# A change to a kernel

A Trainium2 kernel in raw Bass. Each change is traced through the code before it is run; then its result is given, and at the end why.

## The inputs

From the reference program:

~~~python
kernel_name = 'mk_xattn_ffn_d1_seqx_r4_ad2f57'
~~~

The reference program's inputs, by name, type and shape:

~~~text
x: float32 [4, 512, 512]
ctx_2048: float32 [4, 512, 512]
L0_xattn_Wq: float32 [512, 512]
L0_xattn_bq: float32 [512]
L0_xattn_Wkv: float32 [512, 1024]
L0_xattn_bkv: float32 [1024]
L0_xattn_Wp: float32 [512, 512]
L0_xattn_bp: float32 [512]
L0_ffn_router_w: float32 [32, 512]
L0_ffn_expert_bias: float32 [32]
L0_ffn_gate_w: float32 [32, 256, 512]
L0_ffn_up_w: float32 [32, 256, 512]
L0_ffn_down_w: float32 [32, 512, 256]
L0_ffn_shared_gate_w: float32 [256, 512]
L0_ffn_shared_up_w: float32 [256, 512]
L0_ffn_shared_down_w: float32 [512, 256]
~~~

## The kernel

This version passes the check below. Parts that the changes do not touch are left out, as marked.

~~~python
import math
from contextlib import ExitStack
import concourse.bass as bass
from concourse import mybir
F32 = mybir.dt.float32
BF16 = mybir.dt.bfloat16
I32 = mybir.dt.int32
U32 = mybir.dt.uint32
I8 = mybir.dt.int8
U8 = mybir.dt.uint8
U16 = mybir.dt.uint16
ACT = mybir.ActivationFunctionType
ALU = mybir.AluOpType
AX = mybir.AxisListType
P = 128
ROUND = 1.5 * 2.0 ** 23
def attention_and_experts(nc, x, ctx_in, wq, wkv, wp, biases, bv, router, ebias, moe_w, out):
    T, D = x.shape
    TK = ctx_in.shape[0]
    DC = D // P
    HD = 32
    H = D // HD
    TT = T // P
    KT = TK // P
    GK = KT // DC
    E = router.shape[1] // DC
    I = D // 2
# ... lines 28 to 39 stand in the diff
    LATE = TT - EARLY
    QSCALE = 1.0 / math.sqrt(HD)
    LN255 = math.log(255.0)
    EPS = 1e-5
    PAIR = 2 * H
    acc_dram = nc.dram_tensor("acc_dram", (T + P, D), F32, kind="Internal").ap()
    xn2_dram = nc.dram_tensor("xn2_dram", (T, D + E), F32, kind="Internal").ap()
    with ExitStack() as es:
        def sb(name, shape, dt):
            return es.enter_context(nc.sbuf_tensor(name, shape, dt))
        psS = [es.enter_context(nc.psum_tensor(f"psS{c}", [P, HALF], F32)) for c in range(2)]
        psAV = [es.enter_context(nc.psum_tensor(f"psAV{c}", [P, D], F32)) for c in range(2)]
        psT = es.enter_context(nc.psum_tensor("psT", [P, D], F32))
        psP = es.enter_context(nc.psum_tensor("psP", [P, D], F32))
# ... lines 54 to 56 left out
        ones3 = sb("ones3", [3, P], BF16)
        bias3 = sb("bias3", [3, 3 * D], BF16)
        logits = sb("logits", [P, TT, E], F32)
        neghalf = sb("neghalf", [P, 1], F32)
        upper = sb("upper", [P, P], BF16)
        onesb = sb("onesb", [P, P], BF16)
        ebias_sb = sb("ebias_sb", [P, E], F32)
        count = sb("count", [P, P], F32)
# ... lines 65 to 70 stand in the diff
        def cut(words, dt=F32):
            a = mem[:, at[0]:at[0] + words]
            at[0] += words
            assert at[0] <= WORDS, at[0]
            return a if dt == F32 else a.bitcast(dt)
        kT = cut(H * TK // 2, BF16).rearrange("p (h k) -> p h k", h=H)
# ... lines 77 to 85 left out
        xt = cut(D)
        xr = cut(D)
        xn = cut(D)
        xnT = cut(D).rearrange("p (c t) -> p c t", c=DC)
        qst = cut(H * P // 2, BF16).rearrange("p (h j d) -> p h j d", h=H, j=4)
        q8 = cut(D // 4, I8)
        bst = [cut(6) for _ in range(2)]
# ... lines 93 to 99 stand in the diff
        M = cut(2 * NS)
        NB = cut(NS)
        phase_start = at[0]
        ct = [cut(D) for _ in range(4)]
# ... lines 104 to 124 left out
        x1 = cut(D)
        xn2 = cut(D)
# ... lines 127 to 148 left out
        MU = 4
        shared_w = cut(EW)
        ring = cut(RING * EW)
        xg = [cut(D + E) for _ in range(MU)]
        x1g = [cut(D) for _ in range(MU)]
# ... lines 154 to 157 left out
        xT = [cut(D).rearrange("p (c t) -> p c t", c=DC) for _ in range(2)]
# ... lines 159 to 175 left out
        bankT = psT[:]
# ... lines 177 to 182 left out
        def sem(name):
            return es.enter_context(nc.semaphore(name))
        attn_done = sem("attn_done")
        attn_ev = sem("attn_ev")
        attn_mm = sem("attn_mm")
        attn_tr = sem("attn_tr")
        av_done = sem("av_done")
# ... lines 190 to 194 left out
        bias_ready = sem("bias_ready")
# ... lines 196 to 201 left out
        gu_mm = sem("gu_mm")
# ... lines 203 to 216 left out
        logits_cp = sem("logits_cp")
        passed = sem("passed")
        probs_ready = sem("probs_ready")
        q8_ready = sem("q8_ready")
        q_amax = sem("q_amax")
        q_factor = sem("q_factor")
        q_recip = sem("q_recip")
        q_scale = sem("q_scale")
        q_spread = sem("q_spread")
        query_ev = sem("query_ev")
        query_mm = sem("query_mm")
        query_tr = sem("query_tr")
# ... lines 229 to 238 left out
        router_ev = sem("router_ev")
        router_mm = sem("router_mm")
        router_tr = sem("router_tr")
        rz_ready = sem("rz_ready")
        silu_ready = sem("silu_ready")
        tokens_tr = sem("tokens_tr")
# ... lines 245 to 260 left out
        x1_ready = sem("x1_ready")
        x1_stored = sem("x1_stored")
        xT_ready = sem("xT_ready")
        x_again = sem("x_again")
        x_in = sem("x_in")
        xn2_ready = sem("xn2_ready")
        xn2_stored = sem("xn2_stored")
        xn_ready = sem("xn_ready")
        y_ready = sem("y_ready")
# ... lines 270 to 280 left out
        share_kept = sem("share_kept")
# ... lines 282 to 290 left out
        context_in = [sem(f"context_in_{i}") for i in range(4)]
        half_max = [sem(f"half_max_{i}") for i in range(2)]
# ... lines 293 to 299 stand in the diff
        own_in = [sem(f"own_in_{i}") for i in range(MU)]
# ... lines 301 to 307 stand in the diff
        def due(value):
            return not isinstance(value, int) or value > 0
        def apart(eng, value):
            if not isinstance(value, int):
                eng.sem_inc(passed, 1)
        def there(t):
            return not isinstance(t, int) or 0 <= t < TT
        block = es.enter_context(nc.Block())
        def bc(ap, n):
            return ap.unsqueeze(2).to_broadcast([P, ap.shape[1], n])
        def hv(ap):
            return ap.rearrange("p (h d) -> p h d", h=H)
        def pe_query(pe, t, stage):
            if not there(t):
# ... lines 322 to 329 stand in the diff
                    pe.wait_ge(attn_ev, t - 2)
                for c in range(DC):
                    last = nc.tensor.transpose(psT[:, c * P:(c + 1) * P], xn[:, c * P:(c + 1) * P], ident[:])
                last.then_inc(query_tr, 1)
            else:
                c = stage - 1
                if c == 0:
# ... lines 337 to 344 stand in the diff
                    last.then_inc(query_mm, 1)
        def pe_finish(pe, t, stage, bank):
            if not there(t):
                return
            if stage == 0:
                pe.wait_ge(attn_done, t + 1)
                pe.wait_ge(query_ev, t + 3 if not isinstance(t, int) else min(t + 3, TT))
                for c in range(DC):
                    last = nc.tensor.transpose(psT[:, c * P:(c + 1) * P], an[:, c * P:(c + 1) * P], ident[:])
                last.then_inc(attn_tr, 1)
            else:
                c = stage - 1
                if c == 0:
                    pe.wait_ge(attn_ev, t + 1)
                    nc.tensor.matmul(bank[:], ones3[:], bias3[:, 2 * D:3 * D], start=True, stop=False)
                last = nc.tensor.matmul(bank[:], anT[:, c, :], wp_sb[:, c, :], start=False, stop=(c == DC - 1))
                if c == DC - 1:
                    last.then_inc(attn_mm, 1)
        def pe_route(pe, t, stage):
            if not there(t):
# ... lines 365 to 377 stand in the diff
                last.then_inc(router_mm, 1)
        def pe_step(pe, tt, l):
            n, p, h = PAIR * tt + l, l // H, l % H
            t = 2 * tt + p
            def scores(c):
                if due(n):
                    pe.wait_ge(half_max[c], n)
# ... lines 385 to 389 left out
            if there(t):
                if h == 0:
                    pe.wait_ge(queries_moved[p], 16 * (tt + 1))
                scores(0)
            if not isinstance(n, int) or 0 <= n - LAG < TT * H:
                ho, slot, bank = (h - LAG) % H, (l - LAG) % NS, psAV[p if h >= LAG else 1 - p]
                pe.wait_ge(probs_ready, n - LAG + 1)
                if ho == 0 and due(t - 1):
                    pe.wait_ge(x1_ready, t - 1)
                for b in range(KT):
# ... lines 400 to 430 stand in the diff
                    act.wait_ge(attn_mm, t - 1)
# ... lines 432 to 437 stand in the diff
                nc.scalar.activation(p8[slot], S[slot], ACT.Exp, bias=NB[:, slot:slot + 1],
                                         scale=sq[p][:, h:h + 1], accum_out=Z[p][:, h:h + 1]).then_inc(exp_done, 1)
# ... lines 440 to 492 stand in the diff
                nc.vector.reciprocal(rz, Z[1 - p]).then_inc(rz_ready, 1)
                if due(t):
                    dve.wait_ge(rz_ready, t)
# ... lines 496 to 583 stand in the diff
            if h == 2 and there(t - 1):
                if due(t - 1):
# ... lines 586 to 592 stand in the diff
                sp.dma_start(rows(xn2_dram, t - 2)[:, 0:D], xn2).then_inc(xn2_stored, 16)
            if there(t):
                slot, use = l % NS, (PAIR // NS) * tt + l // NS
                sp.wait_ge(exp_done, n + 1)
                apart(sp, n + 1)
                if due(n - NS + 1):
                    sp.wait_ge(probs_ready, n - NS + 1)
                    apart(sp, n - NS + 1)
                sp.dma_start_transpose(pT[slot].rearrange("p (j q) -> p j q", q=P),
                                           p8[slot].bitcast(U16)).then_inc(probs_moved[slot], 16)
            if h == 11 and there(t + 1):
                sp.wait_ge(q_spread, t + 2)
                apart(sp, t + 2)
                if due(H * t):
# ... lines 607 to 613 stand in the diff
                sp.dma_start(rows(acc_dram, t - 1), x1).then_inc(x1_stored, 16)
        def pairs(eng, step):
            for l in range(PAIR):
                step(eng, 0, l)
            with eng.Fori(1, TT // 2 - 1) as tt:
                for l in range(PAIR):
                    step(eng, tt, l)
            for l in range(PAIR):
# ... lines 622 to 666 left out
        def pe_down(pe, k, o, w):
            pe.wait_ge(hT_ready, k + 1)
            if due(k - 1):
                pe.wait_ge(y_ready, k - 1)
            for c in range(I // P):
                last = nc.tensor.matmul(bankY[o], hT[o][:, c, :], w(DC * 2 * I + c * D, D),
                                        start=(c == 0), stop=(c == I // P - 1))
            last.then_inc(down_mm, 1)
        def act_tokens(act, k, o):
            act.wait_ge(tokens_tr, k + 1)
            if due(k - 1):
                act.wait_ge(gu_mm, k - 1)
            nc.scalar.activation(xT[o].rearrange("p c t -> p (c t)"), bankT, ACT.Copy).then_inc(xT_ready, 1)
# ... lines 680 to 772 left out
        def dve_early(dve):
# ... lines 774 to 920 left out
            v_.scalar_tensor_tensor(to_sb, pad_of, part[:, 1:2], slotf_pad, ALU.mult, ALU.add).then_inc(rows_ready, 1)
            early_out(10)
            dve.wait_ge(r_totals, 3)
            v_.tensor_scalar(te_sb, bankX[:, E + P:E + P + NT], E - 1.0, None, ALU.min).then_inc(te_ready, 1)
            early_out(11)
        def sp_early(sp):
# ... lines 927 to 949 stand in the diff
            sp.wait_ge(listed, TOP)
            for s in range(FREE_RING, RING):
                sp.dma_start(ring[:, s * EW:(s + 1) * EW], moe_w[s, :, :]).then_inc(expert_in[s], 16)
            for s in range(RING):
                sp.wait_ge(expert_in[s], 16)
                sp.sem_inc(expert_there, 1)
            sp.wait_ge(r_extra, 2)
            for e in range(RING, E):
# ... lines 958 to 961 left out
                sp.dma_start(ring[:, s * EW:(s + 1) * EW], moe_w[e, :, :]).then_inc(expert_in[s], 16)
# ... lines 963 to 967 left out
        def sp_late(sp):
            extra = sp.value_load(extra_sb[0:1, 0:1], min_val=0, max_val=E // 2)
            end = extra * 2 + (EARLY + SURE)
# ... lines 971 to 986 left out
        def later(kk, l):
            return not isinstance(kk, int) or MU * kk + l > EARLY
# ... lines 989 to 1002 left out
        def pool_gather(pool, kk, l):
            k = MU * kk + l
            pool.wait_ge(tokens_tr, k - MU + 1)
            apart(pool, k)
            if not isinstance(kk, int) or kk > FIRST:
                pool.wait_ge(share_kept, k - MU - EARLY + 1)
                apart(pool, k)
            nc.gpsimd.tensor_copy(gidx[l], column(from_sb, k - EARLY)).then_inc(gidx_ready, 1)
            pool.wait_ge(gidx_ready, k - EARLY + 1)
            apart(pool, k)
            nc.gpsimd.indirect_dma_start(out=xg[l], out_offset=None, in_=xn2_dram,
# ... lines 1014 to 1019 stand in the diff
            nc.gpsimd.tensor_copy(sidx[o], column(to_sb, k - EARLY)).then_inc(sidx_ready, 1)
            pool.wait_ge(sidx_ready, k - EARLY + 1)
            apart(pool, k)
            if later(kk, l):
                pool.wait_ge(added, 16 * (k - EARLY))
                apart(pool, k)
            pool.wait_ge(y_ready, k + 1)
# ... lines 1027 to 1038 stand in the diff
            pool.wait_ge(share_stored, 16)
            for l in range(MU):
                pool_gather(pool, FIRST, l)
            pool.wait_ge(rows_ready, 2)
            for o in range(2):
                pool.wait_ge(y_stored[o], 16 * EARLY // 2)
            routed(pool, pool_step_routed, pool_tail)
        def expert_of(eng, k):
            return eng.value_load(column(te_sb[0:1, :], k - EARLY), min_val=0, max_val=E - 1)
        def weights_of(e):
            return lambda at0, n: ring[:, bass.ds((e % RING) * EW + at0, n)]
        def pe_gathered(pe, kk, l):
            pe.wait_ge(tokens_in[l], 16 * (kk - FIRST + 1))
            pe.wait_ge(xT_ready, MU * kk + l)
            for c in range(DC):
                last = nc.tensor.transpose(bankT[:, c * P:(c + 1) * P], xg[l][:, c * P:(c + 1) * P], ident[:])
            last.then_inc(tokens_tr, 1)
        def pe_routed(pe, kk, l):
# ... lines 1057 to 1071 stand in the diff
                    pe.wait_ge(late_in, 16 * LATE)
                pe.wait_ge(xT_ready, end + 1 + m)
# ... lines 1074 to 1079 stand in the diff
                    late_tokens(m + 1)
# ... lines 1081 to 1087 stand in the diff
            pe_down(pe, end + (LATE - 1), (LATE - 1) % 2, shared_weights)
        def act_routed(act, kk, l):
            k, o, b = MU * kk + l, l % 2, (l - 1) % 2
            if not later(kk, l):
                act_tokens(act, k, o)
            act_tokens(act, k + 1, b)
            if later(kk, l):
# ... lines 1095 to 1104 stand in the diff
        def dve_routed_out(dve, k, o):
            dve.wait_ge(down_mm, k + 1)
            if isinstance(k, int) and k < EARLY + 2:
                dve.wait_ge(y_stored[o], 16 * EARLY // 2)
            else:
                dve.wait_ge(added, 16 * (k - EARLY - 1))
            nc.vector.tensor_scalar(y[o], bankY[o], kept[o], None, ALU.mult).then_inc(y_ready, 1)
        def dve_routed(dve, kk, l):
# ... lines 1113 to 1117 left out
            dve.wait_ge(tokens_tr, k + 1)
            if later(kk, l - 1):
                dve.wait_ge(y_ready, k - 1)
            nc.vector.tensor_copy(kept[o], xg[l][:, bass.ds(e + D, 1)]).then_inc(share_kept, 1)
            dve_hid(dve, k, o)
            if later(kk, l):
                dve.wait_ge(share_kept, k - EARLY)
                dve_routed_out(dve, k - 1, b)
        def dve_late(dve, end):
            def late_out(m):
                dve.wait_ge(down_mm, end + m + 1)
                dve.wait_ge(own_again, 16 * LATE)
                if m >= 2:
                    dve.wait_ge(out_stored[m % 2], 16 * (m // 2))
                nc.vector.tensor_tensor(y[m % 2], bankY[m % 2], x1g[m], ALU.add).then_inc(y_ready, 1)
            for m in range(LATE):
                dve_gate(dve, end + m, m % 2)
                dve_hid(dve, end + m, m % 2)
# ... lines 1136 to 1141 stand in the diff
        @block.sync
        def _(sp):
            sp.dma_start(bias_sb, biases).then_inc(bias_in, 16)
            sp.dma_start(ct[0], rows(ctx_in, 0)).then_inc(context_in[0], 16)
            wkv_chunks = wkv.rearrange("(c p) n -> p c n", p=P)
            sp.dma_start(wkv_sb[:, :, 0:D], wkv_chunks[:, :, 0:D]).then_inc(w_k, 16)
            for r in range(1, 4):
                sp.dma_start(ct[r], rows(ctx_in, r)).then_inc(context_in[r], 16)
# ... lines 1150 to 1166 left out
            def keys(g, prefetch):
                for r in range(4):
                    i = 4 * g + r
                    if prefetch:
                        sp.wait_ge(c_tr, i + 1)
                        apart(sp, i + 1)
                        nxt = ctx_in[bass.ds((i + 4) * P, P), :] if not isinstance(i, int) else rows(ctx_in, i + 4)
                        sp.dma_start(ct[r], nxt).then_inc(context_in[r], 16)
                    sp.wait_ge(k_low, i + 1)
                    apart(sp, i + 1)
                    dst = kT[:, :, bass.ds(i * P, P)] if not isinstance(i, int) else kT[:, :, i * P:(i + 1) * P]
                    sp.dma_start_transpose(dst, kst[r % 2].rearrange("p h j d -> p (h j d)")).then_inc(keys_moved[r % 2], 16)
            keys(0, True)
            with sp.Fori(1, GK - 1) as g:
# ... lines 1181 to 1186 stand in the diff
            sp.dma_start_transpose(qT[0], qst.rearrange("p h j d -> p (h j d)")).then_inc(queries_moved[0], 16)
            for b in range(2):
# ... lines 1189 to 1193 left out
            sp.wait_ge(xn2_stored, 16 * TT)
# ... lines 1195 to 1197 left out
        @block.gpsimd
        def _(pool):
# ... lines 1200 to 1205 stand in the diff
            pool.wait_ge(constants_ready, 5)
            nc.gpsimd.affine_select(out=ident[:], in_=ident[:], compare_op=ALU.not_equal, fill=1.0, base=0,
                                        pattern=[[-1, P]], channel_multiplier=1).then_inc(constants_ready, 1)
            pool.wait_ge(constants_ready, 6)
# ... lines 1210 to 1215 stand in the diff
                if m == 0:
# ... lines 1217 to 1225 stand in the diff
            pool.wait_ge(v_cp, KT // 2)
            pool.wait_ge(v_cp_dve, KT // 2)
# ... lines 1228 to 1231 left out
        def _(act):
# ... lines 1233 to 1254 left out
            def parts(g, r):
# ... lines 1256 to 1260 left out
                nc.scalar.activation(kst[r % 2][:, :, 0, :], hv(ks[r % 2]), ACT.Copy).then_inc(k_high, 1)
                act.wait_ge(k_rest, i + 1)
                nc.scalar.activation(kst[r % 2][:, :, 1, :], hv(kr), ACT.Copy).then_inc(k_mid, 1)
# ... lines 1264 to 1266 left out
            act.wait_ge(query_tr, 1)
            nc.scalar.activation(xnT.rearrange("p c t -> p (c t)"), psT[:], ACT.Copy).then_inc(query_ev, 1)
            for m in range(DC // 2, DC):
                act.wait_ge(v8_ready, m + 1)
                nc.scalar.activation(vTb[:, m, :], vT8[:, m, :], ACT.Copy).then_inc(v_whole_act, 1)
            for b in range(0, KT, 2):
                act.wait_ge(v_tr, b + 1)
# ... lines 1274 to 1279 stand in the diff
        @block.vector
        def _(dve):
            def keys(g):
                for r in range(4):
# ... lines 1284 to 1286 left out
                    nc.vector.tensor_reduce(kamax, hv(ps), AX.X, ALU.max, apply_absolute_value=True).then_inc(k_amax, 1)
                    dve.wait_ge(k_amax, i + 1)
                    nc.vector.tensor_scalar(ksc, kamax, 1.0 / 127.0, 1e-8, ALU.mult, ALU.max).then_inc(k_scale, 1)
                    dve.wait_ge(k_scale, i + 1)
                    nc.vector.reciprocal(krc, ksc).then_inc(k_recip, 1)
                    dve.wait_ge(k_recip, i + 1)
                    nc.vector.tensor_tensor(hv(k8), hv(ps), bc(krc, HD), ALU.mult).then_inc(k_whole, 1)
# ... lines 1294 to 1315 left out
            for j in (1, 0, 2):
                whole = bias_sb[:, j * D:(j + 1) * D]
                for r in range(3):
                    part = bias_rows[:, r, j * D:(j + 1) * D]
                    nc.vector.tensor_copy(part, whole).then_inc(bias_split if r == 2 else bias_part, 1)
                    if r < 2:
                        parts += 1
                        dve.wait_ge(bias_part, parts)
                        nc.vector.tensor_tensor(whole, whole, part, ALU.subtract).then_inc(bias_part, 1)
# ... lines 1325 to 1334 stand in the diff
            dve.wait_ge(v_scale, 1)
            nc.vector.reciprocal(rv, sv).then_inc(v_recip, 1)
# ... lines 1337 to 1343 stand in the diff
            dve.wait_ge(v_cp, KT // 2)
            pairs(dve, dve_step)
# ... lines 1346 to 1348 left out
        def _(pe):
# ... lines 1350 to 1424 left out
    D = x.shape[-1]
# ... lines 1426 to 1452 left out
~~~

## The check

Each version is built for the chip and then run in the instruction-level simulator with its race detector on. The run must end, and the outputs must be finite and agree with the reference within bounds. A version can fail by a data race, a semaphore race, a deadlock, NaN or inf, wrong values, a read of memory that it has not written, or a refusal by the build. The simulator fills memory that was never written with NaN and refuses most reads of bytes that still belong to an earlier tile.

## Change 1, to the kernel above

~~~diff
--- before.py
+++ after.py
@@ -28,12 +28,13 @@
     TOP = 4
     EW = moe_w.shape[2]
     HALF = TK // 2
-    LAG = 5
-    QT = 4
+    LAG = 6
+    BEHIND = 2
+    OUT_AT = (9, 11, 13, 14)
     NS = 4
     SURE = T * TOP // P
     RT = SURE + E
-    NT = RT + 4
+    NT = RT + 6
     RING = 8
     FREE_RING = 5
     EARLY = 12
@@ -65,6 +66,7 @@
         count_i = sb("count_i", [P, P], I32)
         part = sb("part", [P, 2], F32)
         part_i = sb("part_i", [P, 2], I32)
+        ln255 = sb("ln255", [P, 1], F32)
         WORDS = 50900
         mem = sb("mem", [P, WORDS], F32)
         at = [0]
@@ -93,7 +95,8 @@
         mv = [cut(2) for _ in range(2)]
         ve = [cut(1) for _ in range(2)]
         rstd = [cut(1) for _ in range(2)]
-        amax, rq, rc, rz = cut(H), cut(H), cut(H), cut(H)
+        shift = [cut(4)[:, 0:1] for _ in range(2)]
+        amax, rc, rz = cut(H), cut(H), cut(H)
         sq = [cut(H) for _ in range(2)]
         nsq = [cut(H) for _ in range(2)]
         Z = [cut(H) for _ in range(2)]
@@ -293,7 +296,7 @@
         keys_moved = [sem(f"keys_moved_{i}") for i in range(2)]
         ln_ag = [sem(f"ln_ag_{i}") for i in range(2)]
         ln_bn = [sem(f"ln_bn_{i}") for i in range(2)]
-        ln_var = [sem(f"ln_var_{i}") for i in range(2)]
+        ln_root = [sem(f"ln_root_{i}") for i in range(2)]
         out_stored = [sem(f"out_stored_{i}") for i in range(2)]
         expert_in = [sem(f"expert_in_{i}") for i in range(RING)]
         added = sem("added")
@@ -301,7 +304,8 @@
         residual_in = [sem(f"residual_in_{i}") for i in range(MU)]
         probs_moved = [sem(f"probs_moved_{i}") for i in range(NS)]
         queries_moved = [sem(f"queries_moved_{i}") for i in range(2)]
-        rstd_ready = [sem(f"rstd_ready_{i}") for i in range(2)]
+        minus_ready = sem("minus_ready")
+        ln255_ready = sem("ln255_ready")
         scores_made = [sem(f"scores_made_{i}") for i in range(2)]
         tokens_in = [sem(f"tokens_in_{i}") for i in range(4)]
         y_stored = [sem(f"y_stored_{i}") for i in range(2)]
@@ -322,8 +326,8 @@
                 return
             if stage == 0:
                 pe.wait_ge(xn_ready, t + 1)
-                if due(t - 2):
-                    pe.wait_ge(router_ev, t - 2)
+                if due(t - 3):
+                    pe.wait_ge(router_ev, t - 3)
                 if due(t):
                     pe.wait_ge(query_ev, t)
                 if due(t - 2):
@@ -337,8 +341,8 @@
                     pe.wait_ge(query_ev, t + 1)
                     if due(t):
                         pe.wait_ge(q8_ready, t)
-                    if due(t - 2):
-                        pe.wait_ge(logits_cp, t - 2)
+                    if due(t - 3):
+                        pe.wait_ge(logits_cp, t - 3)
                     nc.tensor.matmul(psP[:], ones3[:], bias3[:, 0:D], start=True, stop=False)
                 last = nc.tensor.matmul(psP[:], xnT[:, c, :], wq_sb[:, c, :], start=False, stop=(c == DC - 1))
                 if c == DC - 1:
@@ -365,13 +369,13 @@
                 return
             if stage == 0:
                 pe.wait_ge(xn2_ready, t + 1)
-                pe.wait_ge(attn_ev, t + 1)
+                pe.wait_ge(attn_ev, t + 2 if not isinstance(t, int) else min(t + 2, TT))
                 for c in range(DC):
                     last = nc.tensor.transpose(psT[:, c * P:(c + 1) * P], xn2[:, c * P:(c + 1) * P], ident[:])
                 last.then_inc(router_tr, 1)
             else:
                 pe.wait_ge(router_ev, t + 1)
-                pe.wait_ge(q8_ready, t + 3 if not isinstance(t, int) else min(t + 3, TT))
+                pe.wait_ge(q8_ready, t + 4 if not isinstance(t, int) else min(t + 4, TT))
                 for c in range(DC):
                     last = nc.tensor.matmul(psP[:, 0:E], xn2T[:, c, :], router_sb[:, c, :],
                                             start=(c == 0), stop=(c == DC - 1))
@@ -400,31 +404,31 @@
                     last = nc.tensor.matmul(bank[:, ho * HD:(ho + 1) * HD], pb[slot][:, b // 2, b % 2, :],
                                             v[:, b, ho * HD:(ho + 1) * HD], start=(b == 0), stop=(b == KT - 1))
                 last.then_inc(av_done, 1)
-            if h == 2:
-                pe_route(pe, t - 2, 0)
-            if h == 4:
-                pe_route(pe, t - 2, 1)
-            if h == QT:
-                pe_query(pe, t + 1, 0)
-            if 6 <= h < 6 + DC:
-                pe_query(pe, t + 1, h - 5)
-            if h == 7:
-                pe_finish(pe, t - 1, 0, None)
-            if 10 <= h < 10 + DC:
-                pe_finish(pe, t - 1, h - 9, psAV[1 - p])
             if there(t):
                 scores(1)
+            if h == 2:
+                pe_query(pe, t + 1, 0)
+            if 4 <= h < 4 + DC:
+                pe_query(pe, t + 1, h - 3)
+            if h == 8:
+                pe_finish(pe, t - 1, 0, None)
+            if h in OUT_AT:
+                pe_finish(pe, t - 1, 1 + OUT_AT.index(h), psAV[1 - p])
+            if h == 10:
+                pe_route(pe, t - 2, 0)
+            if h == 12:
+                pe_route(pe, t - 2, 1)
         def act_step(act, tt, l):
             n, p, h = PAIR * tt + l, l // H, l % H
             t = 2 * tt + p
-            if h == 2 and there(t - 2):
+            if h == 10 and there(t - 2):
                 if due(t - 1):
                     act.wait_ge(router_tr, t - 1)
                 nc.scalar.activation(xn2T.rearrange("p c t -> p (c t)"), psT[:], ACT.Copy).then_inc(router_ev, 1)
-            if h == QT and there(t + 1):
+            if h == 2 and there(t + 1):
                 act.wait_ge(query_tr, t + 2)
                 nc.scalar.activation(xnT.rearrange("p c t -> p (c t)"), psT[:], ACT.Copy).then_inc(query_ev, 1)
-            if h == 7 and there(t - 1):
+            if h == 8 and there(t - 1):
                 if due(t):
                     act.wait_ge(attn_tr, t)
                 if due(t - 1):
@@ -432,6 +436,11 @@
                 nc.scalar.activation(anT.rearrange("p c t -> p (c t)"), psT[:], ACT.Copy).then_inc(attn_ev, 1)
             if there(t):
                 slot, use = l % NS, (PAIR // NS) * tt + l // NS
+                if h == 0:
+                    act.wait_ge(minus_ready, t + 1)
+                act.wait_ge(half_max[1], n + 1)
+                nc.scalar.activation(NB[:, slot:slot + 1], M[:, 2 * slot + 1:2 * slot + 2], ACT.Identity,
+                                         bias=ln255[:], scale=nsq[p][:, h:h + 1]).then_inc(bias_ready, 1)
                 act.wait_ge(bias_ready, n + 1)
                 if due(16 * use):
                     act.wait_ge(probs_moved[slot], 16 * use)
@@ -440,53 +449,44 @@
         def dve_mean(dve, k, t):
             dve.wait_ge(ln_bn[k], t + 1)
             apart(dve, t + 1)
+            if due(3 * t):
+                dve.wait_ge(ln_root[k], 3 * t)
+                apart(dve, t + 1)
             nc.vector.bn_aggr(mv[k], bst[k]).then_inc(ln_ag[k], 1)
-        def dve_variance(dve, k, t):
-            dve.wait_ge(ln_ag[k], t + 1)
-            nc.vector.tensor_scalar(ve[k], mv[k][:, 1:2], EPS, None, ALU.add).then_inc(ln_var[k], 1)
-        def dve_query(dve, t, stage, p):
+        def dve_stats(dve, t):
             if not there(t):
                 return
-            if stage == 0:
-                dve.wait_ge(x_in, 16 * (t + 1))
-                nc.vector.bn_stats(bst[0], xt).then_inc(ln_bn[0], 1)
-            elif stage == 1:
-                dve.wait_ge(rstd_ready[0], t + 1)
-                if due(t):
-                    dve.wait_ge(query_tr, t)
-                nc.vector.tensor_scalar(xn, xt, mv[0][:, 0:1], rstd[0], ALU.subtract, ALU.mult).then_inc(xn_ready, 1)
-            else:
-                dve.wait_ge(query_mm, t + 1)
-                nc.vector.tensor_reduce(amax, hv(psP[:]), AX.X, ALU.max, apply_absolute_value=True).then_inc(q_amax, 1)
-                dve.wait_ge(q_amax, t + 1)
-                nc.vector.tensor_scalar(rq, amax, QSCALE / 127.0, 1e-8, ALU.mult, ALU.max).then_inc(q_scale, 1)
-                dve.wait_ge(q_scale, t + 1)
-                nc.vector.tensor_copy(sq[p], rq)
-                nc.vector.reciprocal(rc, rq).then_inc(q_recip, 1)
-                nc.vector.tensor_scalar(nsq[p], rq, -1.0, None, ALU.mult)
-                dve.wait_ge(q_recip, t + 1)
-                nc.vector.tensor_scalar(rz2, rc, QSCALE, None, ALU.mult).then_inc(q_factor, 1)
-                dve.wait_ge(q_factor, t + 1)
-                if due(t):
-                    dve.wait_ge(q_spread, t)
-                nc.vector.tensor_tensor(hv(q8), hv(psP[:]), bc(rz2, HD), ALU.mult).then_inc(q8_ready, 1)
+            dve.wait_ge(x_in, 16 * (t + 1))
+            nc.vector.bn_stats(bst[0], xt).then_inc(ln_bn[0], 1)
+        def dve_scale(dve, t, p):
+            if not there(t):
+                return
+            dve.wait_ge(query_mm, t + 1)
+            nc.vector.tensor_reduce(amax, hv(psP[:]), AX.X, ALU.max, apply_absolute_value=True).then_inc(q_amax, 1)
+            dve.wait_ge(q_amax, t + 1)
+            nc.vector.tensor_scalar(sq[p], amax, QSCALE / 127.0, 1e-8, ALU.mult, ALU.max).then_inc(q_scale, 1)
+            dve.wait_ge(q_scale, t + 1)
+            nc.vector.reciprocal(rc, sq[p]).then_inc(q_recip, 1)
+            dve.wait_ge(q_recip, t + 1)
+            nc.vector.tensor_scalar(rz2, rc, QSCALE, None, ALU.mult).then_inc(q_factor, 1)
+        def dve_whole(dve, t):
+            if not there(t):
+                return
+            dve.wait_ge(q_factor, t + 1)
+            if due(t):
+                dve.wait_ge(q_spread, t)
+            nc.vector.tensor_tensor(hv(q8), hv(psP[:]), bc(rz2, HD), ALU.mult).then_inc(q8_ready, 1)
         rz2 = sb("rz2", [P, H], F32)[:]
         def dve_step(dve, tt, l):
             n, p, h = PAIR * tt + l, l // H, l % H
             t = 2 * tt + p
-            slot, before = l % NS, (l - 1) % NS
+            slot = l % NS
             if there(t):
                 dve.wait_ge(scores_made[0], n + 1)
                 if due(n - NS + 1):
                     dve.wait_ge(exp_done, n - NS + 1)
                 nc.vector.tensor_scalar(S[slot][:, 0:HALF], psS[0][:], 1.0, None, ALU.mult, ALU.max,
                                             accum_out=M[:, 2 * slot:2 * slot + 1]).then_inc(half_max[0], 1)
-            if not isinstance(n, int) or 1 <= n <= TT * H:
-                q, hb = (l - 1) % PAIR // H, (h - 1) % H
-                if due(n):
-                    dve.wait_ge(half_max[1], n)
-                nc.vector.tensor_scalar(NB[:, before:before + 1], M[:, 2 * before + 1:2 * before + 2],
-                                            nsq[q][:, hb:hb + 1], LN255, ALU.mult, ALU.add).then_inc(bias_ready, 1)
             if h == LAG + 1 and there(t - 1):
                 if due(H * t):
                     dve.wait_ge(av_done, H * t)
@@ -496,88 +496,107 @@
                 if due(t - 1):
                     dve.wait_ge(attn_tr, t - 1)
                 nc.vector.tensor_tensor(hv(an), hv(psAV[1 - p][:]), bc(rz, HD), ALU.mult).then_inc(attn_done, 1)
-            if h == 14 and there(t - 1):
+            if h == 15 and there(t - 1):
                 if due(t):
                     dve.wait_ge(attn_mm, t)
                 if due(16 * t):
                     dve.wait_ge(x_again, 16 * t)
                 if due(16 * (t - 1)):
                     dve.wait_ge(x1_stored, 16 * (t - 1))
+                if due(t - 1):
+                    dve.wait_ge(xn2_ready, t - 1)
                 nc.vector.tensor_tensor(x1, psAV[1 - p][:], xr, ALU.add).then_inc(x1_ready, 1)
-            if h == 15 and there(t - 1):
-                if due(t):
-                    dve.wait_ge(x1_ready, t)
-                nc.vector.bn_stats(bst[1], x1).then_inc(ln_bn[1], 1)
+            if h == 13:
+                dve_stats(dve, t + 2)
+            if h == 8:
+                dve_scale(dve, t + 1, 1 - p)
             if h == 0 and there(t - 2):
-                dve_variance(dve, 1, t - 2)
-            if h == 0:
-                dve_query(dve, t + 1, 0, 1 - p)
-            if h == 1 and there(t + 1):
-                dve_variance(dve, 0, t + 1)
+                dve_mean(dve, 1, t - 2)
             if there(t):
                 dve.wait_ge(scores_made[1], n + 1)
                 dve.wait_ge(half_max[0], n + 1)
                 nc.vector.tensor_scalar(S[slot][:, HALF:TK], psS[1][:], 1.0, M[:, 2 * slot:2 * slot + 1],
                                             ALU.mult, ALU.max, accum_out=M[:, 2 * slot + 1:2 * slot + 2]).then_inc(half_max[1], 1)
-            if h == 5 and there(t - 2):
+            if h == 13 and there(t - 2):
                 if due(t - 1):
                     dve.wait_ge(router_mm, t - 1)
                 nc.vector.tensor_copy(logits[:, t - 2, :] if isinstance(t, int)
                                           else logits[:, bass.ds(t - 2, 1), :].rearrange("p a e -> p (a e)"),
                                           psP[:, 0:E]).then_inc(logits_cp, 1)
-            if h == 0 and there(t + 1):
-                dve_mean(dve, 0, t + 1)
-            if h == 1 and there(t - 2):
-                if due(t - 1):
-                    dve.wait_ge(rstd_ready[1], t - 1)
-                nc.vector.tensor_scalar(xn2, x1, mv[1][:, 0:1], rstd[1], ALU.subtract, ALU.mult).then_inc(xn2_ready, 1)
-            if h == 9 and there(t - 2) and due(t - 1):
-                dve.wait_ge(xn2_stored, 16 * (t - 1))
-            if h == 2:
-                dve_query(dve, t + 1, 1, 1 - p)
-            if h == 10:
-                dve_query(dve, t + 1, 2, 1 - p)
+            if h == 13 and there(t + 2):
+                dve_mean(dve, 0, t + 2)
+            if h == 8:
+                dve_whole(dve, t + 1)
             if h == 15 and there(t - 1):
-                dve_mean(dve, 1, t - 1)
+                if due(t):
+                    dve.wait_ge(x1_ready, t)
+                nc.vector.bn_stats(bst[1], x1).then_inc(ln_bn[1], 1)
         def pool_root(pool, k, t):
-            pool.wait_ge(ln_var[k], t + 1)
+            pool.wait_ge(ln_ag[k], t + 1)
             apart(pool, t + 1)
-            nc.gpsimd.tensor_tensor(rstd[k], ve[k], neghalf[:], ALU.pow).then_inc(rstd_ready[k], 1)
+            nc.gpsimd.tensor_scalar(ve[k], mv[k][:, 1:2], EPS, 1.0, ALU.add, ALU.mult).then_inc(ln_root[k], 1)
+            pool.wait_ge(ln_root[k], 3 * t + 1)
+            apart(pool, t + 1)
+            nc.gpsimd.tensor_tensor(rstd[k], ve[k], neghalf[:], ALU.pow).then_inc(ln_root[k], 1)
+            pool.wait_ge(ln_root[k], 3 * t + 2)
+            apart(pool, t + 1)
+            nc.gpsimd.tensor_scalar(shift[k], mv[k][:, 0:1], rstd[k], -1.0, ALU.mult, ALU.mult).then_inc(ln_root[k], 1)
+        def pool_normal(pool, t):
+            pool.wait_ge(ln_root[0], 3 * t + 3)
+            apart(pool, t + 1)
+            if due(t):
+                pool.wait_ge(query_tr, t)
+                apart(pool, t)
+            nc.gpsimd.tensor_scalar(xn, xt, rstd[0], shift[0], ALU.mult, ALU.add).then_inc(xn_ready, 1)
+        def pool_spread(pool, t, p):
+            pool.wait_ge(q8_ready, t + 1)
+            apart(pool, t + 1)
+            nc.gpsimd.tensor_scalar(nsq[p], sq[p], -1.0, 1.0, ALU.mult, ALU.mult).then_inc(minus_ready, 1)
+            nc.gpsimd.tensor_scalar(qst, hv(q8).unsqueeze(2).to_broadcast([P, H, 4, HD]),
+                                        1.0, 0.0, ALU.mult, ALU.add).then_inc(q_spread, 1)
         def pool_step(pool, tt, l):
             n, p, h = PAIR * tt + l, l // H, l % H
             t = 2 * tt + p
-            if isinstance(n, int) and n == 0:
-                pool_root(pool, 0, 1)
-            if h == 14 and there(t - 1):
-                pool_root(pool, 1, t - 1)
-            if h == 14 and there(t + 2):
-                pool_root(pool, 0, t + 2)
-            if h == 8 and there(t + 1):
-                pool.wait_ge(q8_ready, t + 2)
-                apart(pool, t + 2)
-                pool.wait_ge(queries_moved[p], 16 * (tt + 1))
-                apart(pool, 16 * (tt + 1))
-                nc.gpsimd.tensor_scalar(qst, hv(q8).unsqueeze(2).to_broadcast([P, H, 4, HD]),
-                                            1.0, 0.0, ALU.mult, ALU.add).then_inc(q_spread, 1)
-            if there(t):
-                slot, use = l % NS, (PAIR // NS) * tt + l // NS
+            if not isinstance(n, int) or 0 <= n - BEHIND < TT * H:
+                m = n - BEHIND
+                slot = (l - BEHIND) % NS
+                use = (PAIR // NS) * tt + (l - BEHIND) // NS
                 pool.wait_ge(probs_moved[slot], 16 * (use + 1))
                 apart(pool, 16 * (use + 1))
-                if due(n - NS + 1):
-                    pool.wait_ge(av_done, n - NS + 1)
-                    apart(pool, n - NS + 1)
+                if due(m - NS + 1):
+                    pool.wait_ge(av_done, m - NS + 1)
+                    apart(pool, m - NS + 1)
                 nc.gpsimd.tensor_scalar(
                     pb[slot], pT[slot].bitcast(U8).rearrange("p (j q b) -> p j b q", b=2, q=P),
                     1.0, 0.0, ALU.mult, ALU.add).then_inc(probs_ready, 1)
+            if h == 1 and there(t - 2):
+                pool_root(pool, 1, t - 2)
+            if h == 2 and there(t - 2):
+                if isinstance(t, int):
+                    pool.wait_ge(ln_root[1], 3 * (t - 2) + 3)
+                else:
+                    pool.wait_ge(ln_root[1], 3 * t - 3)
+                    apart(pool, t)
+                if due(t - 2):
+                    pool.wait_ge(xn2_stored, 16 * (t - 2))
+                    apart(pool, t)
+                    pool.wait_ge(router_tr, t - 2)
+                    apart(pool, t)
+                nc.gpsimd.tensor_scalar(xn2, x1, rstd[1], shift[1], ALU.mult, ALU.add).then_inc(xn2_ready, 1)
+            if h == 9 and there(t + 1):
+                pool.wait_ge(queries_moved[p], 16 * (tt + 1))
+                apart(pool, 16 * (tt + 1))
+                pool_spread(pool, t + 1, 1 - p)
+            if h == 14 and there(t + 2):
+                pool_root(pool, 0, t + 2)
+            if h == 15 and there(t + 2):
+                pool_normal(pool, t + 2)
         def rows(ap, t):
             return ap[t * P:(t + 1) * P, :] if isinstance(t, int) else ap[bass.ds(t * P, P), :]
         def sp_step(sp, tt, l):
             n, p, h = PAIR * tt + l, l // H, l % H
             t = 2 * tt + p
-            if isinstance(n, int) and n == 0:
-                sp.wait_ge(xn_ready, 1)
-                sp.dma_start(xt, rows(x, 1)).then_inc(x_in, 16)
-            if h == 6 and there(t + 2):
+            if h == 2 and there(t + 2):
                 sp.wait_ge(xn_ready, t + 2)
                 apart(sp, t + 2)
                 sp.dma_start(xt, rows(x, t + 2)).then_inc(x_in, 16)
@@ -586,7 +605,7 @@
                     sp.wait_ge(x1_ready, t - 1)
                     apart(sp, t - 1)
                 sp.dma_start(xr, rows(x, t - 1)).then_inc(x_again, 16)
-            if h == 1 and there(t - 2):
+            if h == 5 and there(t - 2):
                 if due(t - 1):
                     sp.wait_ge(xn2_ready, t - 1)
                     apart(sp, t - 1)
@@ -607,7 +626,7 @@
                     sp.wait_ge(scores_made[1], H * t)
                     apart(sp, H * t)
                 sp.dma_start_transpose(qT[1 - p], qst.rearrange("p h j d -> p (h j d)")).then_inc(queries_moved[1 - p], 16)
-            if h == 14 and there(t - 1):
+            if h == 15 and there(t - 1):
                 if due(t):
                     sp.wait_ge(x1_ready, t)
                     apart(sp, t)
@@ -927,23 +946,28 @@
             sp.wait_ge(av_done, TT * H)
             sp.wait_ge(router_mm, TT)
             sp.wait_ge(logits_cp, TT)
+            def tokens(k):
+                sp.dma_start(xg[k % MU][:, 0:D], rows(xn2_dram, k)[:, 0:D]).then_inc(own_in[k % MU], 16)
+            def residual(k):
+                sp.dma_start(x1g[k % MU], rows(acc_dram, k)).then_inc(residual_in[k % MU], 16)
+            tokens(0)
             sp.dma_start(shared_w, moe_w[E, :, :]).then_inc(shared_in, 16)
-            for k in range(EARLY + 2):
-                if k < EARLY:
-                    if k >= MU:
-                        sp.wait_ge(tokens_tr, k - MU + 1)
-                    sp.dma_start(xg[k % MU][:, 0:D], rows(xn2_dram, k)[:, 0:D]).then_inc(own_in[k % MU], 16)
-                    if k >= MU:
-                        sp.wait_ge(y_ready, k - MU + 1)
-                    sp.dma_start(x1g[k % MU], rows(acc_dram, k)).then_inc(residual_in[k % MU], 16)
-                if 2 <= k < 2 + FREE_RING:
-                    sp.dma_start(ring[:, (k - 2) * EW:(k - 1) * EW], moe_w[k - 2, :, :]).then_inc(expert_in[k - 2], 16)
-                if k == 5:
+            for k in range(1, MU):
+                tokens(k)
+            for k in range(MU):
+                residual(k)
+            for k in range(EARLY):
+                if k < FREE_RING:
+                    sp.dma_start(ring[:, k * EW:(k + 1) * EW], moe_w[k, :, :]).then_inc(expert_in[k], 16)
+                sp.wait_ge(y_ready, k + 1)
+                sp.dma_start(rows(acc_dram, k), y[k % 2]).then_inc(y_stored[k % 2], 16)
+                if k + MU < EARLY:
+                    sp.wait_ge(tokens_tr, k + 1)
+                    tokens(k + MU)
+                    residual(k + MU)
+                if k == 3:
                     sp.wait_ge(share_ready, 1)
                     sp.dma_start(xn2_dram[:, D:D + E].rearrange("(t p) e -> p t e", p=P), share).then_inc(share_stored, 16)
-                if k >= 2:
-                    sp.wait_ge(y_ready, k - 1)
-                    sp.dma_start(rows(acc_dram, k - 2), y[k % 2]).then_inc(y_stored[k % 2], 16)
             for m in range(LATE):
                 sp.dma_start(xs[m], rows(xn2_dram, EARLY + m)[:, 0:D]).then_inc(late_in, 16)
         def sp_experts(sp):
@@ -1014,6 +1038,9 @@
                                          in_offset=bass.IndirectOffsetOnAxis(gidx[l], 0)).then_inc(tokens_in[l], 16)
         def pool_step_routed(pool, kk, l):
             k, o = MU * kk + l, l % 2
+            if not later(kk, l):
+                pool_gather(pool, kk + 1, l)
+            pool_gather(pool, kk + (l + 5) // MU, (l + 1) % MU)
             if later(kk, l - 1):
                 pool.wait_ge(added, 16 * (k - EARLY - 1))
                 apart(pool, k)
@@ -1027,12 +1054,11 @@
             apart(pool, k)
             nc.gpsimd.indirect_dma_start(out=acc_dram, out_offset=bass.IndirectOffsetOnAxis(sidx[o], 0), in_=y[o],
                                          in_offset=None, compute_op=ALU.add).then_inc(added, 16)
-            pool_gather(pool, kk + 1, l)
         def pool_tail(pool, end):
             pool.wait_ge(added, 16 * (end - EARLY))
             apart(pool, end)
             for l in range(MU):
-                pool.wait_ge(tokens_in[l], 16 * ((end - EARLY + MU + MU - 1 - l) // MU))
+                pool.wait_ge(tokens_in[l], 16 * ((end - EARLY + 5 + MU - 1 - l) // MU))
                 apart(pool, end)
         def pool_routed(pool):
             pool.wait_ge(rows_ready, 1)
@@ -1057,15 +1083,18 @@
             k, o, b = MU * kk + l, l % 2, (l - 1) % 2
             if not later(kk, l):
                 pe.wait_ge(te_ready, 1)
+            e = expert_of(pe, k)
+            if later(kk, l):
+                w_before = weights_of(expert_of(pe, k - 1))
+            else:
                 pe_gathered(pe, kk, l)
             pe_gathered(pe, kk + (l + 1) // MU, (l + 1) % MU)
             if later(kk, l):
                 pe_hidden(pe, k - 1, b)
-            e = expert_of(pe, k)
             pe.wait_ge(expert_there, e + 1)
             pe_up(pe, k, o, weights_of(e))
             if later(kk, l):
-                pe_down(pe, k - 1, b, weights_of(expert_of(pe, k - 1)))
+                pe_down(pe, k - 1, b, w_before)
         def pe_late(pe, end):
             def late_tokens(m):
                 if m == 0:
@@ -1074,6 +1103,7 @@
                 for c in range(DC):
                     last = nc.tensor.transpose(bankT[:, c * P:(c + 1) * P], xs[m][:, c * P:(c + 1) * P], ident[:])
                 last.then_inc(tokens_tr, 1)
+            last_weights = weights_of(expert_of(pe, end - 1))
             late_tokens(0)
             for m in range(LATE):
                 if m + 1 < LATE:
@@ -1081,7 +1111,7 @@
                 pe_hidden(pe, end + (m - 1), (m + 1) % 2)
                 pe_up(pe, end + m, m % 2, shared_weights, end + (m + 1), (m + 1) % 2)
                 if m == 0:
-                    pe_down(pe, end - 1, 1, weights_of(expert_of(pe, end - 1)))
+                    pe_down(pe, end - 1, 1, last_weights)
                 else:
                     pe_down(pe, end + (m - 1), (m + 1) % 2, shared_weights)
             pe_hidden(pe, end + (LATE - 1), (LATE - 1) % 2)
@@ -1095,10 +1125,14 @@
                 act_hidden(act, k - 1, b)
             act_silu(act, k, o)
         def act_late(act, end):
-            act_tokens(act, end + 1, 1)
+            def late_tokens(m):
+                act.wait_ge(tokens_tr, end + (m + 2))
+                act.wait_ge(gu_mm, end + (m - 1))
+                nc.scalar.activation(xT[(m + 1) % 2].rearrange("p c t -> p (c t)"), bankT, ACT.Copy).then_inc(xT_ready, 1)
+            late_tokens(0)
             for m in range(LATE):
                 if m + 1 < LATE:
-                    act_tokens(act, end + (m + 2), m % 2)
+                    late_tokens(m + 1)
                 act_hidden(act, end + (m - 1), (m + 1) % 2)
                 act_silu(act, end + m, m % 2)
             act_hidden(act, end + (LATE - 1), (LATE - 1) % 2)
@@ -1136,6 +1170,8 @@
                 if m == 0:
                     dve.wait_ge(share_kept, end - EARLY)
                     dve_routed_out(dve, end - 1, 1)
+                    dve.wait_ge(added, 16 * (end - EARLY - 1))
+                    dve.sem_inc(share_kept, 1)
                 else:
                     late_out(m - 1)
             late_out(LATE - 1)
@@ -1181,6 +1217,8 @@
                 keys(g, True)
             keys(GK - 1, False)
             sp.wait_ge(spare_zero, 16)
+            sp.wait_ge(xn_ready, 1)
+            sp.dma_start(xt, rows(x, 1)).then_inc(x_in, 16)
             sp.wait_ge(q_spread, 1)
             sp.wait_ge(v_mm, 4 * GK)
             sp.wait_ge(k_mm, KT)
@@ -1200,6 +1238,7 @@
             nc.gpsimd.memset(xr, 0.0).then_inc(y_zero, 1)
             nc.gpsimd.memset(ident[:], 0.0).then_inc(constants_ready, 1)
             nc.gpsimd.memset(neghalf[:], -0.5).then_inc(constants_ready, 1)
+            nc.gpsimd.memset(ln255[:], LN255).then_inc(ln255_ready, 1)
             nc.gpsimd.memset(ones3[:], 1.0).then_inc(constants_ready, 1)
             for b in range(2):
                 nc.gpsimd.memset(kst[b][:, :, 3, :], 0.0).then_inc(constants_ready, 1)
@@ -1210,6 +1249,7 @@
             nc.gpsimd.tensor_copy(identb[:], ident[:]).then_inc(constants_ready, 1)
             pool_constants(pool)
             pool_root(pool, 0, 0)
+            pool_normal(pool, 0)
             for m in range(DC // 2):
                 pool.wait_ge(v8_ready, m + 1)
                 apart(pool, m + 1)
@@ -1217,9 +1257,9 @@
                     pool.wait_ge(v_mm, 4 * GK)
                     pool.wait_ge(k_mm, KT)
                 nc.gpsimd.tensor_scalar(vTb[:, m, :], vT8[:, m, :], 1.0, 0.0, ALU.mult, ALU.add).then_inc(v_whole, 1)
-            pool.wait_ge(q8_ready, 1)
-            nc.gpsimd.tensor_scalar(qst, hv(q8).unsqueeze(2).to_broadcast([P, H, 4, HD]),
-                                        1.0, 0.0, ALU.mult, ALU.add).then_inc(q_spread, 1)
+            pool_spread(pool, 0, 0)
+            pool_root(pool, 0, 1)
+            pool_normal(pool, 1)
             pool.wait_ge(w_p, 32)
             for c in range(DC):
                 nc.gpsimd.tensor_scalar(wp_sb[:, c, :], wp_sb[:, c, :], sv[:, c:c + 1], 1.0, ALU.mult, ALU.mult).then_inc(wp_scaled, 1)
@@ -1274,6 +1314,7 @@
                 nc.scalar.activation(v[:, b, :], psT[:, 0:D // 2].bitcast(BF16), ACT.Copy).then_inc(v_cp, 1)
             act.wait_ge(v_cp, KT // 2)
             act.wait_ge(v_cp_dve, KT // 2)
+            act.wait_ge(ln255_ready, 1)
             pairs(act, act_step)
             act_early(act)
             routed(act, act_routed, act_late)
@@ -1325,10 +1366,8 @@
                         parts += 1
                         dve.wait_ge(bias_part, parts)
             keys(0)
-            dve_query(dve, 0, 0, 0)
+            dve_stats(dve, 0)
             dve_mean(dve, 0, 0)
-            dve_variance(dve, 0, 0)
-            dve_query(dve, 0, 1, 0)
             with dve.Fori(1, GK) as g:
                 keys(g)
             nc.vector.tensor_scalar(sv, svm, 1.0 / 127.0, 1e-8, ALU.mult, ALU.max).then_inc(v_scale, 1)
@@ -1337,7 +1376,10 @@
             dve.wait_ge(v_recip, 1)
             for m in range(DC):
                 nc.vector.tensor_scalar(vT8[:, m, :], vT[:, m, :], rv[:, m:m + 1], None, ALU.mult).then_inc(v8_ready, 1)
-            dve_query(dve, 0, 2, 0)
+            dve_scale(dve, 0, 0)
+            dve_whole(dve, 0)
+            dve_stats(dve, 1)
+            dve_mean(dve, 0, 1)
             for b in range(1, KT, 2):
                 dve.wait_ge(v_tr, b + 1)
                 nc.vector.tensor_copy(v[:, b, :], psO[:, 0:D // 2].bitcast(BF16)).then_inc(v_cp_dve, 1)
~~~

### Trace

1. Hunks, in order.
- Constants: LAG 5 to 6, BEHIND=2, OUT_AT, NT=RT+6.
- Buffers: `ln255`, `shift`; `rq` removed. Semaphores: `ln_root`, `minus_ready`, `ln255_ready` replace `ln_var`, `rstd_ready`.
- PE: psT/psP waits in query and route; new places for query (h=2, 4..7), finish (8, OUT_AT), route (10, 12).
- ACT: copies moved to h=2, 8, 10; it now makes NB.
- DVE: stats, mean, scale, whole moved.
- Pool: root with shift, xn, xn2, nsq; probabilities two steps late.
- SP: xt, xn2 and x1 transfers moved; `sp_early` reordered.
- Routed phase: gather five ahead, tail count, early register loads, `act_late` waits, extra `share_kept` increment.
- Prologue: tile 1 normalised early.

2. Space and semaphores. `shift` adds 8 words, `rq` frees H=16 of them, and `ln255` is a 4-byte column. Named semaphores: four go, four come. `ln255` is written by a Pool memset and ACT waits `ln255_ready, 1` before `pairs`.

3. psT turns. In tile t the order is query(t+1) h=2, finish(t-1) h=8, route(t-2) h=10. Query waits `router_ev, t-2` for route(t-3). Finish waits `query_ev, t+2`. Route waits `attn_ev, t`. At t=TT+1 only route(TT-1) remains; route(TT-2) stage 1 had waited `router_ev, TT-1` on the same queue, so its copy is out. At t=0, does query(1) overwrite psT while ACT still copies v? PE has first passed `half_max` 1 for step 1, and DVE enters `pairs` only after `v_cp`. Closed.

4. psP turns. Query(t+1) waits `q8_ready, t+1` and `logits_cp, t-2`; route(t-2) waits `q8_ready` min(t+2, TT). At t=TT+1 no query stands between route(TT-2) and route(TT-1). What orders the logits copy of TT-2? Route waits `xn2_ready, TT`; Pool's xn2 needs `ln_ag[1]` TT, made by DVE at h=0 of TT+1, behind the logits copy at h=13 of TT on that strict FIFO. The link holds through `xn2_ready`.

5. psAV. At h=6 AV of tile t starts in psAV[p] after `x1_ready, t-1`, covering tile t-2. Steps h<6 write psAV[1-p], finishing tile t-1 at h=5. DVE reads at h=7 after `av_done, 16t`; projection writes 9, 11, 13, 14 after `attn_ev`, hence after `attn_done`. DVE at h=15 waits `attn_mm, t`. Banks stay apart.

6. Probabilities. Pool step n treats m=n-2. For l=0, slot=2 and use=8tt-1, equal to m//4. It waits `av_done, m-3`, that is AV(m-4), issued in PE step m+2=n. PE step n asks `probs_ready, n-5`, from Pool step n-4. First trip n=2, m=0: `probs_moved[0]` 16, no AV wait. Last m=TT*H-1 comes at n=TT*H+1. SP transpose n asks `probs_ready, n-3`, from Pool step n-2. No cycle.

7. NB on ACT. It waits `half_max[1], n+1`, reads M and nsq[p], then waits `bias_ready` before Exp. DVE rewrites M only after `exp_done, n-3`. nsq comes under `minus_ready, t+1`; tile 0 from `pool_spread(0, 0)`, count 1. Does the new sq[1-p] at h=8 overtake tile t-1's Exp? DVE has waited exp_done 16t+5, past that tile. nsq[1-p] follows `q8_ready`, so it is ordered as well.

8. Normalisation. `ln_root` gains three per tile. Mean of tile j waits 3j, so mv has no reader left. Shift is -mean*rstd; x*rstd+shift matches the old formula. Pool's waits 3t+1, 3t+2, 3t+3 order ve, rstd and shift. xn waits `query_tr, j` for tile j. xt is reloaded after `xn_ready, t+2`, count of tile t+1, whose stats precede it. In the dynamic case `3 * t - 3` equals 3(t-2)+3.

9. x1 and xn2. x1 of t-1 waits `xn2_ready, t-1`, which covers Pool's read of t-2, and `x1_stored, 16(t-1)`. xn2 of t-2 waits `xn2_stored` and `router_tr` at t-2, both met in tile t-1 (SP h=5, PE h=10). SP h=5 waits xn2_ready t-1, made at Pool h=2, which needs only transpose 16t. No cycle.

10. Other blocking orders. ACT h=8 waits for PE h=8, which needs DVE h=7, which needs PE h=5. ACT h=10 waits PE h=10, needing xn2 from Pool h=2 and attn_ev from ACT h=8. DVE h=8 needs PE h=7. Pool h=9 needs DVE h=8; SP h=11 needs Pool h=9. Pool h=14 needs DVE h=13, whose logits need PE h=12 and ACT h=10. Each points backwards.

11. Prologue. DVE stats(1) needs x_in 32; SP issues it after keys and `xn_ready, 1`, before `q_spread, 1`. Pool then has `ln_ag[0]` 2. Mean(1) waits ln_root 3, met by root(0). The loop's first load, h=2 of t=0, asks xn_ready 2. It runs.

12. `sp_early`. Tokens 0..3 start before the loop; k+4 follows `tokens_tr, k+1`, residual k+4 follows `y_ready, k+1`. The share wait now comes with y 0..3 stored and tokens to 7 loaded, against y 0..2 and tokens to 5 before, so it demands no more. The aliasing of the phase-two buffers is left out, but attention's end waits precede all of it.

13. Gathers. Step 12 gathers 16 and 17, step 13 gathers 18, step k gathers k+5. Slot and kk: l=3 gives kk+2, slot 0. It waits tokens_tr k+2 and share_kept k-EARLY+2. At k=end-1 that is end-EARLY+1, one above what `dve_routed` makes; `dve_late` adds it after `added, 16 * (end - EARLY - 1)`, met by step end-2. `dve_routed_out(end-1)` before it needs no later Pool work. tokens_tr end+1 comes from the overrun transpose. Total gathers end-EARLY+5, as in the tail; highest column RT+4 lies under NT=RT+6.

14. `act_late`. For m=0 it waits `gu_mm, end-1`, yet xT[1] is read by the up of end-1, count end. Does ACT overwrite it? It also waits `tokens_tr, end+2`, posted by late transpose 0, issued behind pe_up(end-1). The Trainium skill's page on TensorE says matmuls start and complete in program order, so that read is over. For m=1 the buffer held the unused overrun token; for m=2 it needs gu_mm end+1, exactly the wait.

15. PE register loads. te_sb is read after `te_ready` at the first step and never rewritten in the printed lines; the saved values name the same experts.

16. Tail length of `pairs` is in left-out lines; logits of the last tile now need l=29 of the extra pair. The printed lines do not show a shorter tail. The riskiest access is xT[1] in `act_late`, closed by `act.wait_ge(tokens_tr, end + (m + 2))`. The forecast is a pass, with residual doubt on unseen tail and aliasing lines.

Verdict before the run: it passes the check (chance of passing: 83 in 100).

### Result

The version passed the check. It also gave the right result on a Trainium2 chip.

## Why change 1 passed

A near version failed with a semaphore race:

~~~text
SemaphoreRace: DVE (I-5625) increments semaphore 196:share_kept from 78 to 79 and is not ordered after Pool (I-2334)'s wait for it >= 78, which can be met by DVE (I-5505) (incremented it to 78) and also by this update: on hardware the wait may pass after either.
~~~

From that version to this one:

~~~diff
--- before.py
+++ after.py
@@ -1165,5 +1165,4 @@
                     dve.wait_ge(out_stored[m % 2], 16 * (m // 2))
                 nc.vector.tensor_tensor(y[m % 2], bankY[m % 2], x1g[m], ALU.add).then_inc(y_ready, 1)
-            dve.sem_inc(share_kept, 1)
             for m in range(LATE):
                 dve_gate(dve, end + m, m % 2)
@@ -1172,4 +1171,6 @@
                     dve.wait_ge(share_kept, end - EARLY)
                     dve_routed_out(dve, end - 1, 1)
+                    dve.wait_ge(added, 16 * (end - EARLY - 1))
+                    dve.sem_inc(share_kept, 1)
                 else:
                     late_out(m - 1)
~~~

The Pool queue now gathers five steps ahead. In `pool_gather`, step k's lookahead waits for `share_kept` at k - EARLY + 2. The last step, end - 1, therefore asks for end - EARLY + 1, while `dve_routed` makes only end - EARLY increments. `dve_late` must supply the missing one, and where it does so is the delicate point.

Step end - 2 waits for exactly end - EARLY, then issues its scatter, the (end - EARLY - 1)th increment of `added`. In this version `dve.wait_ge(added, 16 * (end - EARLY - 1))` stands before `dve.sem_inc(share_kept, 1)`. The extra increment therefore comes after Pool has passed its wait for end - EARLY. It does not deadlock: that scatter needs nothing from the extra increment, and only step end - 1 does.

The near version ran `dve.sem_inc(share_kept, 1)` before the loop, with no such wait. Its message fits: Pool's wait for >= 78 could be met by I-5505, which raised the count to 78, or by I-5625, which raised it from 78 to 79. The two versions differ only in where the extra increment stands and in the wait on `added` before it. That increment raises the count from end - EARLY to end - EARLY + 1, so 78 is end - EARLY and the wait is that of step end - 2. The rule, that an increment able to meet an earlier wait must be ordered after it or after the increments that the wait counted, fits the message; the ordering comes from the code.

The trace in hindsight. The forecast was right. Step 13 decided it: it found the missing increment and the `added` line before it, and its counts hold. It used that line only to exclude a hang, and did not ask whether the increment to end - EARLY + 1 could meet Pool's wait for end - EARLY. Step 16 then ranked `act_late`'s xT[1] as riskiest, not this place.

False: step 9, "which needs only transpose 16t". Pool's queue at h=2 also waits for `av_done` 16t - 3, `ln_root[1]` 3t - 3, `xn2_stored` 16(t - 2) and `router_tr` t - 2. None of these closes a cycle.

Steps 12 and 16 rested on left-out aliasing and tail lines; the passing run settles both doubts for these inputs.

To carry over. When a change deepens a lookahead and adds an increment to feed its last wait, check both that the increment comes and that, for each earlier, lower wait on that semaphore which it could also meet, it is ordered after the wait or after the increments that the wait counted.
